# Two-layer graph network with top-p filtered attention over node tiles

A Trainium2 kernel in raw Bass, and a series of changes to it. Each change is traced through the code, then its result is given.

The kernel works on `T` tiles of 128 nodes: a first sweep casts and transposes the adjacency and aggregates features, a middle block normalises and projects queries and keys, and `diffusion_step` runs for each of two steps. In each step ScalarE forms a row of exponentials in `pb`, and VectorE's `search` brackets a threshold whose kept mass reaches `NUCLEUS` of the row. `take` then adds entries below the threshold eight at a time, and `settle` repeats it while GpSimd's `partition_all_reduce` reports an unsettled row. TensorE transposes and multiplies the masked rows, with its outputs in eight PSUM banks, and SP moves tiles to and from HBM. Semaphores order the engines: many buffers have two slots with counts per use, and `Chain` makes VectorE wait for the completion of its own dependent instructions.

## The inputs

The reference program's inputs, by name, type and shape:

~~~text
x: float32 [3327, 256]
adj: float32 [3327, 3327]
L0_gnn_W: float32 [256, 256]
L0_gnn_b: float32 [256]
L1_gnn_W1: float32 [256, 64]
L1_gnn_W2: float32 [64, 64]
L1_gnn_W3: float32 [256, 64]
L1_gnn_U1: float32 [2, 256, 256]
L1_gnn_U2: float32 [2, 256, 256]
L1_gnn_U3: float32 [2, 256, 256]
L1_gnn_gamma: float32 [256]
L1_gnn_beta: float32 [256]
~~~

## The kernel

This version passes the check below. Parts that the changes do not touch are left out, as marked.

~~~python
import math
import numpy as np
import concourse.bass as bass
from concourse import mybir
class Idx:
    def __init__(self, g, off, base=0):
        self.g, self.off, self.base = g, off, base
        self.static = isinstance(g, int)
        self.t = 2 * g + off
        self.n = 2 * g + (off + base)
        self.slot = off % 2
        self.use = g + (off + base) // 2
        self.use_here = g + off // 2
    def __add__(self, d):
        return Idx(self.g, self.off + d, self.base)
    def inside(self, tiles):
        return not self.static or 0 <= self.t < tiles
    def ring(self, per, c):
        s = per * (self.off + self.base) + c
        return s % 2, per * self.g + s // 2
def gnn_program(nc, x, adj, W, b, W1, W2, W3, U1, U2, U3, gamma, beta, out):
    f32, f16, i32 = mybir.dt.float32, mybir.dt.float16, mybir.dt.int32
    ALU, ACT, AX = mybir.AluOpType, mybir.ActivationFunctionType, mybir.AxisListType
    P = 128
    N, D = x.shape
    DA = W2.shape[0]
    KD = D // P
    T = -(-N // P)
    NP = T * P
    LAST = N - (T - 1) * P
    EPS = 1e-5
    SCALE = 1024.0
    NUCLEUS = 0.9
    CW = 512
    LCH = [(c, min(CW, N - c)) for c in range(0, N, CW)]
    TCH = [(c, min(4, T - c)) for c in range(0, T, 4)]
    HCH = [(c, min(8, T - c)) for c in range(0, T, 8)]
    NL, NT, NH = len(LCH), len(TCH), len(HCH)
    RANGE = math.log(N / (1 - NUCLEUS)) + 0.01
    SEARCH = ((5, 2, 2.5), (6, 3, 4.0))
    KMAX = 2 + max(b for b, _, _ in SEARCH)
    ROUNDS = (3, 8, -(-N // 8))
    LOOKS = len(ROUNDS)
    BIG = 2.0 ** 40
    TAKE = 6
    LINKS = [1 + 3 * b - 2 + 10 + 7 * n + 1 + TAKE for b, n, _ in SEARCH]
    adjT_d = nc.dram_tensor("adjT_d", [T, P, T * P], f16, kind="Internal").ap()
    q_d = nc.dram_tensor("q_d", [2, T, DA, P], f32, kind="Internal").ap()
    x1_d = nc.dram_tensor("x1_d", [P, T * D], f32, kind="Internal").ap()
    y_d = nc.dram_tensor("y_d", [T, P, D], f32, kind="Internal").ap()
    xa_d = nc.dram_tensor("xa_d", [T, P, D], f32, kind="Internal").ap()
    def sb(name, shape, dt):
        return nc.alloc_sbuf_tensor(name, shape, dt)
    sem_names = {}
    def sem(name):
        if name not in sem_names:
            sem_names[name] = nc.alloc_semaphore(name)
        return sem_names[name]
    def sem2(name):
        return [sem(f"{name}_{u}") for u in range(2)]
    regA = sb("regA", [P, T * D], f32)
    regB = sb("regB", [P, T * 2 * D], f32)
# ... lines 63 to 66 left out
    pb = [pb_all[:, u * NP:(u + 1) * NP] for u in range(2)]
    below = sb("below", [P, N + 8], f32)
    pt = [sb(f"pt{u}", [P, CW], f32) for u in range(2)]
    parts = regA[:, :].bitcast(f16).rearrange("p (t c) -> p t c", c=2 * D)
# ... lines 71 to 76 left out
    ident16 = sb("ident16", [P, P], f16)
    padone = sb("padone", [P, 1], f32)
    early = below[:, :]
    w_sb = early[:, 0:KD * D].rearrange("p (k d) -> p k d", d=D)
    b_bc = early[:, KD * D:(KD + 1) * D]
# ... lines 82 to 109 left out
    xf_sb = [sb(f"xf_sb{u}", [P, D], f32) for u in range(2)]
    xb_sb = [sb(f"xb_sb{u}", [P, D], f32) for u in range(2)]
    xo_sb = [sb(f"xo_sb{u}", [P, D], f32) for u in range(2)]
    xk_sb = sb("xk_sb", [P, D], f32)
    zt = sb("zt", [P, 6, P], f32)
    y_sb = [sb(f"y_sb{u}", [P, D], f32) for u in range(2)]
    qs = [sb(f"qs{u}", [P, P], f32) for u in range(2)]
    qo = sb("qo", [DA, P], f32)
    negmax = [sb(f"negmax{u}", [P, 1], f32) for u in range(2)]
    thr = [sb(f"thr{u}", [P, KMAX], f32) for u in range(2)]
    mass = [sb(f"mass{u}", [P, KMAX], f32) for u in range(2)]
    target = sb("target", [P, 1], f32)
    pad_target = sb("pad_target", [P, 1], f32)
    factor = sb("factor", [P, 1], f32)
    is_lo = sb("is_lo", [P, KMAX], f32)
    wk = sb("wk", [P, KMAX], f32)
    lo = sb("lo", [P, 2], f32)
    hi = sb("hi", [P, 2], f32)
    cur = sb("cur", [P, 2], f32)
    m_lo = sb("m_lo", [P, 1], i32)
    m_hi = sb("m_hi", [P, 1], i32)
    frac = sb("frac", [P, 4], f32)
    ones8 = sb("ones8", [P, 8], f32)
    top8 = sb("top8", [P, 8], f32)
    take8 = sb("take8", [P, 8], f32)
    run9 = sb("run9", [P, 9], f32)
    run8 = sb("run8", [P, 8], f32)
    unsettled = sb("unsettled", [P, 1], f32)
    any_un = sb("any_un", [P, LOOKS], f32)
    tick = sb("tick", [1, 1 + LOOKS], f32)
    pool_tick = sb("pool_tick", [P, LOOKS], f32)
    rkept = [sb(f"rkept{u}", [P, 1], f32) for u in range(2)]
    bank = [nc.alloc_psum_tensor(f"bank{i}", [P, CW], f32) for i in range(8)]
    def bank16(i):
        return bank[i][:, :].bitcast(f16)
    class Chain:
        def __init__(self, eng, name, base=0):
            self.eng, self.sem, self.base, self.count = eng, sem(name), base, 0
        def link(self, ins, hold=False):
            self.count += 1
            ins.then_inc(self.sem, 1)
            self.eng.wait_ge(self.sem, self.base + self.count)
            if hold:
                nc.vector.memset(tick[:, 0:1], 0.0)
    def layernorm_scalars(dve, call, scale):
        ch = Chain(dve, "ln_chain", base=7 * call)
        ch.link(nc.vector.tensor_scalar(ve[:, :], mv[:, :, 1], EPS, None, ALU.add))
        ch.eng.sem_inc(sem("ln_var"), 1)
        dve.wait_ge(sem("ln_sqrt"), call + 1)
        ch.link(nc.vector.reciprocal(sd[:, :], sd[:, :]))
        ch.link(nc.vector.tensor_tensor(lt[:, :], sd[:, :], sd[:, :], ALU.mult))
        ch.link(nc.vector.tensor_tensor(lt[:, :], lt[:, :], ve[:, :], ALU.mult))
        ch.link(nc.vector.tensor_scalar(lt[:, :], lt[:, :], -0.5 * scale, 1.5 * scale, ALU.mult, ALU.add))
        ch.link(nc.vector.tensor_tensor(ly[:, :, 0], sd[:, :], lt[:, :], ALU.mult))
        ch.link(nc.vector.tensor_tensor(lt[:, :], mv[:, :, 0], ly[:, :, 0], ALU.mult))
        nc.vector.tensor_scalar(lb[:, :, 0], lt[:, :], -1.0, None, ALU.mult).then_inc(sem("ln_ready"), 1)
    def layernorm_sqrt(act, call):
        act.wait_ge(sem("ln_var"), call + 1)
        nc.scalar.activation(sd[:, :], ve[:, :], ACT.Sqrt).then_inc(sem("ln_sqrt"), 1)
    def sweep(eng, first, loop_from, pairs, last, body, base=0):
        for i in range(first, loop_from):
            body(Idx(0, i, base))
        with eng.Fori(0, pairs) as g:
            for u in range(2):
                body(Idx(g, loop_from + u, base))
        for i in range(loop_from + 2 * pairs, last):
            body(Idx(0, i, base))
    def dyn(i):
        return i.t
    def adj_sweep(eng, body):
        sweep(eng, -2, 3, (T - 6) // 2, T + 1, body)
    def bc(v):
        return v.partition_broadcast(P)
    XH = T // 2
    with nc.Block() as block:
        @block.sync
        def _(sp):
# ... lines 187 to 198 left out
            def body(i):
                j = i + 2
                if j.inside(T):
                    sp.wait_ge(sem2("adj_in_free")[j.slot], j.use)
                    if j.static and j.t == T - 1:
                        for r0, r1 in ((0, even), (even, LAST)):
                            if r1 > r0:
                                sp.dma_start(adj_in[j.slot][r0:r1, 0:N], adj[(T - 1) * P + r0:(T - 1) * P + r1, :])\
                                    .then_inc(sem("adj_last_loaded"), 16)
                    else:
                        sp.dma_start(adj_in[j.slot][:, 0:N], adj_t[dyn(j)]).then_inc(sem2("adj_loaded")[j.slot], 16)
                if i.inside(T):
                    sp.wait_ge(sem2("at_ready")[i.slot], NH * (i.use + 1))
                    sp.dma_start(adjT_d[dyn(i)], at[i.slot][:, :, :].rearrange("p t c -> p (t c)"))\
                        .then_inc(sem2("at_stored")[i.slot], 16)
            adj_t = adj[0:(T - 1) * P, :].rearrange("(t p) n -> t p n", p=P)
            adj_sweep(sp, body)
            for u in range(2):
                sp.wait_ge(sem2("at_stored")[u], 16 * (T // 2))
        @block.gpsimd
        def _(pool):
            nc.gpsimd.memset(ident[:, :], 0.0).then_inc(sem("const_chain"), 1)
            nc.gpsimd.memset(padone[:, :], 1.0).then_inc(sem("const_chain"), 1)
            for u in range(2):
                nc.gpsimd.memset(adj_in[u][:, N:NP], 0.0).then_inc(sem("adj_pad"), 1)
            pool.wait_ge(sem("const_chain"), 2)
            nc.gpsimd.affine_select(out=ident[:, :], in_=ident[:, :], compare_op=ALU.not_equal, fill=1.0, base=0,
                                    pattern=[[-1, P]], channel_multiplier=1).then_inc(sem("const_chain"), 1)
            nc.gpsimd.affine_select(out=padone[:, :], in_=padone[:, :], compare_op=ALU.is_ge, fill=0.0, base=-LAST,
                                    pattern=[[0, 1]], channel_multiplier=1).then_inc(sem("consts"), 1)
            pool.wait_ge(sem("const_chain"), 3)
            nc.gpsimd.tensor_copy(ident16[:, :], ident[:, :]).then_inc(sem("consts"), 1)
            def low(i):
                pool.wait_ge(sem2("norm_hi")[i.slot], i.use + 1)
                nc.gpsimd.tensor_tensor(parts[:, i.t, D:2 * D], xo_sb[i.slot][:, :], parts[:, i.t, 0:D], ALU.subtract)\
                    .then_inc(sem2("norm_lo")[i.slot], 1)
            sweep(pool, 0, 2, T // 2 - 1, T, low)
        @block.scalar
        def _(act):
            layernorm_sqrt(act, 0)
            act.wait_ge(sem("ln_ready"), 1)
            def split(i):
                act.wait_ge(sem2("norm_lo")[i.slot], i.use)
                nc.scalar.activation(xo_sb[i.slot][:, :], x_all[:, i.t, :], ACT.Relu, bias=lb[:, i.t, :], scale=ly[:, i.t, :])\
                    .then_inc(sem2("normed")[i.slot], 1)
                act.wait_ge(sem2("normed")[i.slot], i.use + 1)
                nc.scalar.activation(parts[:, i.t, 0:D], xo_sb[i.slot][:, :], ACT.Copy).then_inc(sem2("norm_hi")[i.slot], 1)
# ... lines 246 to 251 left out
            def body(i):
                j = i + 2
                if j.inside(T):
                    if j.static and j.t == T - 1:
                        act.wait_ge(sem("adj_last_loaded"), 16 * (2 if LAST % 16 and LAST > 16 else 1))
                    else:
                        act.wait_ge(sem2("adj_loaded")[j.slot], 16 * (j.use + 1))
                    act.wait_ge(sem2("adj16_free")[j.slot], j.use)
                    nc.scalar.activation(adj16[j.slot], adj_in[j.slot], ACT.Copy, accum_out=rowsum[:, j.t, :])\
                        .then_inc(sem2("adj16_ready")[j.slot], 1)
                    act.wait_ge(sem2("adj16_ready")[j.slot], j.use + 1)
                    act.sem_inc(sem2("adj_in_free")[j.slot], 1)
                k = i + -1
                if k.inside(T):
                    act.wait_ge(sem("aggT_psum"), k.n + 1)
                    nc.scalar.activation(zt[:, 0:KD, :], bank[4][:, 0:KD * P].rearrange("p (k c) -> p k c", c=P), ACT.Copy,
                                         scale=1.0 / SCALE).then_inc(sem("aggT"), 1)
                if i.inside(T):
                    act.wait_ge(sem2("agg_psum")[i.slot], i.use + 1)
                    act.wait_ge(sem2("agg_sum")[i.slot], i.use)
                    nc.scalar.activation(t256[i.slot][:, 0, :], bank[2 + i.slot][:, D:2 * D], ACT.Copy)\
                        .then_inc(sem2("agg_lo")[i.slot], 1)
            adj_sweep(act, body)
        @block.vector
        def _(dve):
# ... lines 277 to 279 left out
            nc.vector.memset(colsum[:, :], 0.0).then_inc(sem("colsum"), 1)
            dve.wait_ge(sem("x_loaded"), 16 * (3 + (1 if LAST % 16 and LAST > 16 else 0)))
            with dve.Fori(0, T) as t:
                nc.vector.bn_stats(stats[:, t, :], x_all[:, t, :]).then_inc(sem("ln_stats"), 1)
# ... lines 284 to 289 left out
            def body(i):
                j = i + 1
                if j.inside(T):
                    dve.wait_ge(sem2("at_used")[j.slot], j.use)
                    dve.wait_ge(sem2("at_stored")[j.slot], 16 * j.use)
                    for c, (t0, n) in enumerate(HCH):
                        s, use = j.ring(NH, c)
                        dve.wait_ge(sem2("tr_psum")[s], use + 1)
                        nc.vector.tensor_copy(at[j.slot][:, t0:t0 + n, :],
                                              bank16(s)[:, 0:n * P].rearrange("p (t c) -> p t c", c=P))\
                            .then_inc(sem2("at_ready")[j.slot], 1)
                        dve.wait_ge(sem2("at_ready")[j.slot], NH * j.use + c + 1)
                        dve.sem_inc(sem2("tr_free")[s], 1)
                    cols = LAST if (j.static and j.t == T - 1) else P
                    dve.wait_ge(sem("colsum"), j.n + 1)
                    nc.vector.tensor_reduce(cs_tmp[:, :], at[j.slot][:, :, 0:cols], AX.X, ALU.add).then_inc(sem("cs_tmp"), 1)
                    dve.wait_ge(sem("cs_tmp"), j.n + 1)
                    nc.vector.tensor_tensor(colsum[:, :], colsum[:, :], cs_tmp[:, :], ALU.add).then_inc(sem("colsum"), 1)
                if i.inside(T):
                    dve.wait_ge(sem2("agg_lo")[i.slot], i.use + 1)
                    dve.wait_ge(sem2("agg_used")[i.slot], i.use)
                    nc.vector.tensor_tensor(xf_sb[i.slot][:, :], bank[2 + i.slot][:, 0:D], t256[i.slot][:, 0, :], ALU.add)\
                        .then_inc(sem2("agg_sum")[i.slot], 1)
                k = i + -1
                if k.inside(T):
                    dve.wait_ge(sem("hw_psum"), k.n + 1)
                    nc.vector.scalar_tensor_tensor(out=xa[:, k.t, :], in0=b_bc, scalar=rowsum[:, k.t, :],
                                                   in1=bank[5][:, 0:D], op0=ALU.mult, op1=ALU.add).then_inc(sem("hw_done"), 1)
            adj_sweep(dve, body)
            _ = ch
# ... lines 320 to 370 left out
    with nc.Block() as block:
# ... lines 372 to 377 left out
            def body(i):
                sp.wait_ge(sem2("q_out")[i.slot], i.use + 1)
                sp.dma_start(q_d[0, dyn(i)], qs[i.slot][0:DA, :]).then_inc(sem2("q_stored")[i.slot], 16)
# ... lines 381 to 386 left out
        def _(dve):
# ... lines 388 to 395 left out
            ch.link(nc.vector.tensor_reduce(ratio[:, :], lt[:, :], AX.X, ALU.max))
            nc.vector.tensor_scalar(ratio[:, :], ratio[:, :], 1.0, None, ALU.max).then_inc(sem("ratio"), 1)
            dve.wait_ge(sem("ratio_all"), 1)
            ch.link(nc.vector.reciprocal(kappa[:, :], ratio_all[:, :]))
            ch.link(nc.vector.tensor_scalar(rinv_s[:, :, 0], rinv[:, :, 0], 1.0 / SCALE, None, ALU.mult))
            ch.link(nc.vector.tensor_scalar(cinv_r[:, :, 0], cinv[:, :, 0], ratio_all[:, :], 1.0 / SCALE, ALU.mult, ALU.mult))
            with dve.Fori(0, T) as t:
                nc.vector.scalar_tensor_tensor(out=x_all[:, t, :], in0=xa[:, t, :], scalar=rdeg[:, t, :],
                                               in1=x_all[:, t, :], op0=ALU.mult, op1=ALU.add).then_inc(sem("x1"), 1)
            dve.wait_ge(sem("x1"), T)
            with dve.Fori(0, T) as t:
# ... lines 407 to 412 left out
            def body(i):
                dve.wait_ge(sem2("norm_hi")[i.slot], i.use + 1 + T // 2)
                nc.vector.scalar_tensor_tensor(out=parts[:, i.t, D:2 * D], in0=xo_sb[i.slot][:, :], scalar=SCALE,
                                               in1=parts[:, i.t, 0:D], op0=ALU.mult, op1=ALU.subtract)\
                    .then_inc(sem2("norm_lo")[i.slot], 1)
                dve.wait_ge(sem2("qk_psum")[i.slot], i.use + 1)
                dve.wait_ge(sem2("q_stored")[i.slot], 16 * i.use)
                nc.vector.tensor_copy(qs[i.slot][0:DA, :], bank[2 + i.slot][0:DA, 0:P]).then_inc(sem2("q_out")[i.slot], 1)
                nc.vector.tensor_copy(keys[0:DA, bass.ds(i.t * P, P)], bank[2 + i.slot][0:DA, P:2 * P])\
                    .then_inc(sem2("qk_done")[i.slot], 1)
            sweep(dve, 0, 2, T // 2 - 1, T, body)
        @block.gpsimd
        def _(pool):
            pool.wait_ge(sem("ratio"), 1)
            nc.gpsimd.partition_all_reduce(ratio_all[:, :], ratio[:, :], P, bass.bass_isa.ReduceOp.max).then_inc(sem("ratio_all"), 1)
            def body(i):
                pool.wait_ge(sem2("normed")[i.slot], i.use + 1 + T // 2)
                nc.gpsimd.tensor_copy(xa[:, i.t, :], xo_sb[i.slot][:, :]).then_inc(sem2("xa_copied")[i.slot], 1)
            sweep(pool, 0, 2, T // 2 - 1, T, body)
        @block.scalar
# ... lines 433 to 435 left out
            def body(i):
                act.wait_ge(sem2("xa_copied")[i.slot], i.use)
                act.wait_ge(sem2("norm_lo")[i.slot], i.use + T // 2)
                act.wait_ge(sem2("XT_psum")[i.slot], i.use)
                nc.scalar.activation(xo_sb[i.slot][:, :], x_all[:, i.t, :], ACT.Relu, bias=lb[:, i.t, :], scale=ly[:, i.t, :])\
                    .then_inc(sem2("normed")[i.slot], 1)
                act.wait_ge(sem2("normed")[i.slot], i.use + 1 + T // 2)
                nc.scalar.activation(parts[:, i.t, 0:D], xo_sb[i.slot][:, :], ACT.Copy, scale=SCALE).then_inc(sem2("norm_hi")[i.slot], 1)
                act.wait_ge(sem2("XT_psum")[i.slot], i.use + 1)
                act.wait_ge(sem2("qk_psum")[i.slot], i.use)
                nc.scalar.activation(t256[i.slot][:, 0, :], bank[i.slot][:, 0:D], ACT.Copy).then_inc(sem2("XT")[i.slot], 1)
# ... lines 447 to 449 left out
            def body(i):
                pe.wait_ge(sem2("normed")[i.slot], i.use + 1 + T // 2)
                pe.wait_ge(sem2("XT")[i.slot], i.use)
                for c in range(KD):
                    last = nc.tensor.transpose(bank[i.slot][:, c * P:(c + 1) * P], xo_sb[i.slot][:, c * P:(c + 1) * P], ident[:, :])
                last.then_inc(sem2("XT_psum")[i.slot], 1)
                pe.wait_ge(sem2("XT")[i.slot], i.use + 1)
                pe.wait_ge(sem2("qk_done")[i.slot], i.use)
                for n, w in enumerate((wq_sb, w3_sb)):
                    for c in range(KD):
                        last = nc.tensor.matmul(bank[2 + i.slot][0:DA, n * P:(n + 1) * P], w[:, c, :],
                                                t256[i.slot][:, 0, c * P:(c + 1) * P], start=(c == 0), stop=(c == KD - 1))
                last.then_inc(sem2("qk_psum")[i.slot], 1)
            sweep(pe, 0, 2, T // 2 - 1, T, body)
    def diffusion_step(s):
        first = s == 0
        row = slice(s * DA, (s + 1) * DA)
        def S(name):
            return sem(f"step_{name}")
        def S2(name):
            return sem2(f"step_{name}")
        def step_sweep(eng, body):
            sweep(eng, -1, 3, (T - 4) // 2, T + 1, body, base=s * T)
        with nc.Block() as block:
            @block.sync
            def _(sp):
# ... lines 476 to 479 left out
                def body(i):
                    j, k = i + 1, i + -1
                    if j.inside(T):
                        sp.wait_ge(S2("at_used")[j.slot], j.use)
                        sp.dma_start(at[j.slot][:, :, :].rearrange("p t c -> p (t c)"), adjT_d[dyn(j)])\
                            .then_inc(S2("at_loaded")[j.slot], 16)
                    if j.inside(T):
                        sp.wait_ge(S2("logits_done")[j.slot], NL * j.use)
                        sp.dma_start(qs[j.slot][row, :], q_d[s, dyn(j)]).then_inc(S2("q_loaded")[j.slot], 16)
                    if not first and i.inside(T):
                        sp.wait_ge(S2("y_done")[i.slot], i.use)
                        sp.dma_start(y_sb[i.slot][:, :], y_d[dyn(i)]).then_inc(S2("y_loaded")[i.slot], 16)
                    if first and k.inside(T):
                        sp.wait_ge(S("qk_done"), k.n + 1)
                        sp.dma_start(q_d[1, dyn(k)], qo[:, :]).then_inc(S("qo_stored"), 16)
                        sp.wait_ge(S2("xo")[k.slot], k.use + 1)
                        sp.dma_start(xa_d[dyn(k)], xo_sb[k.slot][:, :]).then_inc(S2("xo_stored")[k.slot], 16)
                        sp.wait_ge(S2("y_done")[k.slot], k.use + 1)
                        sp.dma_start(y_d[dyn(k)], y_sb[k.slot][:, :]).then_inc(S2("y_stored")[k.slot], 16)
                step_sweep(sp, body)
                if first:
                    sp.wait_ge(S("qo_stored"), 16 * T)
                    for u in range(2):
                        sp.wait_ge(S2("xo_stored")[u], 16 * (T // 2))
                        sp.wait_ge(S2("y_stored")[u], 16 * (T // 2))
            @block.gpsimd
            def _(pool):
                if first:
                    for u in range(2):
                        nc.gpsimd.memset(pb[u][:, N:NP], 0.0).then_inc(S("p_pad"), 1)
                def body(i):
                    j, k = i + 1, i + -1
                    if j.inside(T):
                        pool.wait_ge(S2("at_loaded")[j.slot], 16 * (j.use + 1))
                        nc.gpsimd.tensor_tensor(at[j.slot][:, j.t, :], at[j.slot][:, j.t, :], ident16[:, :], ALU.add)\
                            .then_inc(S2("st_ready")[j.slot], 1)
                    if i.inside(T):
                        for n in range(LOOKS):
                            pool.wait_ge(S("unsettled"), LOOKS * i.n + n + 1)
                            nc.gpsimd.tensor_tensor(pool_tick[:, n:n + 1], padone[:, :], padone[:, :], ALU.add)
                            nc.gpsimd.partition_all_reduce(any_un[:, n:n + 1], unsettled[:, :], P, bass.bass_isa.ReduceOp.max)\
                                .then_inc(S("any_un"), 1)
                    if first and k.inside(T):
                        pool.wait_ge(S2("fb_hi")[k.slot], 3 * (k.use + 1))
                        nc.gpsimd.tensor_tensor(parts_fb[:, k.t, D:2 * D], xf_sb[k.slot][:, :], parts_fb[:, k.t, 0:D], ALU.subtract)\
                            .then_inc(S2("fb_lo")[k.slot], 1)
                        nc.gpsimd.tensor_tensor(parts_fb[:, k.t, 3 * D:4 * D], xk_sb[:, :], parts_fb[:, k.t, 2 * D:3 * D], ALU.subtract)\
                            .then_inc(S2("fb_lo")[k.slot], 1)
                step_sweep(pool, body)
            @block.scalar
            def _(act):
                def body(i):
                    j, k = i + 1, i + -1
                    if k.inside(T):
# ... lines 534 to 547 left out
                        nc.scalar.activation(zt[:, 0:4, :].rearrange("p k c -> p (k c)"), bank[7][:, :], ACT.Copy,
                                             scale=(1.0 / SCALE if first else 1.0)).then_inc(S("fbT"), 1)
                        act.wait_ge(S("px_psum"), k.n + 1)
                        act.wait_ge(S2("xoT_psum_of")[k.slot], k.use)
# ... lines 552 to 555 left out
                    if j.inside(T):
                        act.wait_ge(S("p_pad"), 2)
                        act.wait_ge(S2("p_used")[j.slot], j.use)
                        for c, (c0, w) in enumerate(LCH):
# ... lines 560 to 562 left out
                            act.wait_ge(S2("logits_done")[j.slot], NL * j.use + c + 1)
                            act.sem_inc(S2("logits_free")[sl], 1)
                    if k.inside(T):
                        act.wait_ge(S("xoT_psum"), k.n + 1)
                        nc.scalar.activation(zt[:, 4:6, :].rearrange("p k c -> p (k c)"), bank[7][:, 0:D], ACT.Copy).then_inc(S("xoT"), 1)
                    if i.inside(T):
                        act.wait_ge(S("sx_psum"), i.n + 1)
                        if first:
                            for n, sc in enumerate((rinv, cinv)):
                                nc.scalar.activation(t256[i.slot][:, n, :], bank[5][:, D:2 * D], ACT.Copy, scale=sc[:, i.t, :])\
                                    .then_inc(S2("sx_lo")[i.slot], 1)
                        else:
                            for n, sc in enumerate((rinv_s, cinv_r)):
                                nc.scalar.activation(t256[i.slot][:, n, :], bank[5 + n][:, D:2 * D], ACT.Copy, scale=sc[:, i.t, :])\
                                    .then_inc(S2("sx_lo")[i.slot], 1)
                    if first and k.inside(T):
                        act.wait_ge(S("z_psum"), k.n + 1)
                        r1 = slice(DA, 2 * DA)
                        act.wait_ge(S("qo_stored"), 16 * k.n)
                        nc.scalar.activation(qo[:, :], bank[7][0:DA, D:D + P], ACT.Copy)
                        nc.scalar.activation(keys[r1, bass.ds(k.t * P, P)], bank[7][0:DA, D + P:D + 2 * P], ACT.Copy)\
                            .then_inc(S("qk_done"), 1)
                    if j.inside(T):
                        act.wait_ge(S2("negmax")[j.slot], j.use + 1)
                        nc.scalar.activation(pb[j.slot][:, 0:N], pb[j.slot][:, 0:N], ACT.Exp, bias=negmax[j.slot][:, :],
                                             accum_out=mass[j.slot][:, 0:1]).then_inc(S2("p_ready")[j.slot], 1)
                step_sweep(act, body)
            @block.vector
            def _(dve):
                bisections, interpolations, aim = SEARCH[s]
                K = 2 + bisections
                if first:
                    nc.vector.memset(ones8[:, :], 1.0)
                    for u in range(2):
                        for c, v in ((0, math.exp(-RANGE)), (1, 1.0 + 1e-6), (2, math.exp(-RANGE / 2))):
                            nc.vector.memset(thr[u][:, c:c + 1], v)
                        nc.vector.memset(mass[u][:, 1:2], 0.0)
                    nc.vector.tensor_scalar(pad_target[:, :], padone[:, :], -4.0 * BIG, None, ALU.mult)
                    last = nc.vector.memset(below[:, N:N + 8], 0.0)
                    last.then_inc(S("search_consts"), 1)
                    dve.wait_ge(S("search_consts"), 1)
                def evaluate(ch, p, t, m):
                    ch.link(nc.vector.scalar_tensor_tensor(out=below[:, 0:N], in0=p, scalar=t, in1=p,
                                                           op0=ALU.is_ge, op1=ALU.mult, accum_out=m))
                def narrow(ch, p, last=False):
                    evaluate(ch, p, cur[:, 0:1], cur[:, 1:2])
                    nc.vector.tensor_scalar(m_lo[:, :], cur[:, 1:2], target[:, :], None, ALU.is_ge)
                    ch.link(nc.vector.tensor_scalar(m_hi[:, :], cur[:, 1:2], target[:, :], None, ALU.is_lt), hold=True)
                    nc.vector.copy_predicated(lo[:, :], m_lo[:, :].to_broadcast([P, 2]), cur[:, :])
                    ch.link(nc.vector.copy_predicated(hi[:, :], m_hi[:, :].to_broadcast([P, 2]), cur[:, :]), hold=last)
                def search(i):
                    p, th, ms = pb[i.slot][:, 0:N], thr[i.slot], mass[i.slot]
                    ch = Chain(dve, "step_search", base=i.t * LINKS[s] + sum(LINKS[:s]) * T)
                    dve.wait_ge(S2("p_ready")[i.slot], i.use + 1)
                    if i.static and i.t == T - 1:
                        ch.link(nc.vector.tensor_scalar(target[:, :], ms[:, 0:1], NUCLEUS, pad_target[:, :], ALU.mult, ALU.add))
                    else:
                        ch.link(nc.vector.tensor_scalar(target[:, :], ms[:, 0:1], NUCLEUS, None, ALU.mult))
                    for e in range(bisections):
                        evaluate(ch, p, th[:, 2 + e:3 + e], ms[:, 2 + e:3 + e])
                        if e < bisections - 1:
                            d = RANGE / 2 ** (e + 2)
                            up, down = math.exp(d), math.exp(-d)
                            ch.link(nc.vector.tensor_scalar(factor[:, :], ms[:, 2 + e:3 + e], target[:, :], up - down, ALU.is_ge, ALU.mult))
                            ch.link(nc.vector.scalar_tensor_tensor(out=th[:, 3 + e:4 + e], in0=factor[:, :], scalar=down,
                                                                   in1=th[:, 2 + e:3 + e], op0=ALU.add, op1=ALU.mult))
                    t, m, f, w = th[:, 0:K], ms[:, 0:K], is_lo[:, 0:K], wk[:, 0:K]
                    ch.link(nc.vector.tensor_scalar(f, m, target[:, :], None, ALU.is_ge))
                    ch.link(nc.vector.tensor_tensor(w, f, t, ALU.mult))
                    ch.link(nc.vector.tensor_reduce(lo[:, 0:1], w, AX.X, ALU.max))
                    ch.link(nc.vector.scalar_tensor_tensor(out=w, in0=f, scalar=BIG, in1=t, op0=ALU.mult, op1=ALU.add))
                    ch.link(nc.vector.tensor_reduce(hi[:, 0:1], w, AX.X, ALU.min))
                    ch.link(nc.vector.scalar_tensor_tensor(out=w, in0=f, scalar=-BIG, in1=m, op0=ALU.mult, op1=ALU.add))
                    ch.link(nc.vector.tensor_reduce(hi[:, 1:2], w, AX.X, ALU.max))
                    ch.link(nc.vector.tensor_scalar(w, f, -BIG, BIG, ALU.mult, ALU.add))
                    ch.link(nc.vector.tensor_tensor(w, w, m, ALU.add))
                    ch.link(nc.vector.tensor_reduce(lo[:, 1:2], w, AX.X, ALU.min))
                    for e in range(interpolations):
                        nc.vector.tensor_tensor(frac[:, 0:1], lo[:, 1:2], hi[:, 1:2], ALU.subtract)
                        ch.link(nc.vector.scalar_tensor_tensor(out=frac[:, 1:2], in0=hi[:, 0:1], scalar=-aim, in1=target[:, :],
                                                               op0=ALU.mult, op1=ALU.add))
                        nc.vector.tensor_scalar(frac[:, 1:2], frac[:, 1:2], hi[:, 1:2], 0.0, ALU.subtract, ALU.max)
                        nc.vector.tensor_tensor(frac[:, 2:3], hi[:, 0:1], lo[:, 0:1], ALU.subtract)
                        ch.link(nc.vector.reciprocal(frac[:, 0:1], frac[:, 0:1]))
                        ch.link(nc.vector.scalar_tensor_tensor(out=frac[:, 3:4], in0=frac[:, 1:2], scalar=frac[:, 0:1], in1=frac[:, 2:3],
                                                               op0=ALU.mult, op1=ALU.mult))
                        ch.link(nc.vector.tensor_tensor(cur[:, 0:1], hi[:, 0:1], frac[:, 3:4], ALU.subtract))
                        narrow(ch, p)
                    nc.vector.tensor_copy(run9[:, 0:1], hi[:, 1:2])
                    dve.wait_ge(S("any_un"), LOOKS * i.n)
                    ch.link(nc.vector.scalar_tensor_tensor(out=below[:, 0:N], in0=p, scalar=hi[:, 0:1], in1=p,
                                                           op0=ALU.is_lt, op1=ALU.mult), hold=True)
                    take(ch)
                    dve.sem_inc(S("unsettled"), 1)
                    assert ch.count == LINKS[s], ch.count
                def take(ch):
                    ch.link(nc.vector.max(top8[:, :], below[:, :]))
                    ch.link(nc.vector.tensor_tensor_scan(run9[:, 1:9], ones8[:, :], top8[:, :], run9[:, 0:1], ALU.mult, ALU.add))
                    ch.link(nc.vector.scalar_tensor_tensor(out=take8[:, :], in0=run9[:, 0:8], scalar=target[:, :], in1=top8[:, :],
                                                           op0=ALU.is_lt, op1=ALU.mult))
                    ch.link(nc.vector.tensor_tensor_scan(run8[:, :], ones8[:, :], take8[:, :], run9[:, 0:1], ALU.mult, ALU.add))
                    nc.vector.tensor_copy(run9[:, 0:1], run8[:, 7:8])
                    ch.link(nc.vector.tensor_scalar(unsettled[:, :], run8[:, 7:8], target[:, :], None, ALU.is_lt), hold=True)
                    ch.link(nc.vector.match_replace(below[:, :], take8[:, :], below[:, :], 0.0), hold=True)
                def look(i, n):
                    dve.wait_ge(S("any_un"), LOOKS * i.n + n)
                    nc.vector.memset(tick[:, n:n + 1], 0.0)
                    return dve.value_load(any_un[0:1, n - 1:n].bitcast(i32))
                def settle(i, level=0):
                    links = TAKE * ROUNDS[level]
                    done = S(f"settle_{level}")
                    with dve.If(look(i, level + 1) > 0):
                        with dve.Fori(0, ROUNDS[level]) as g:
                            take(Chain(dve, f"step_settle_{level}", base=links * i.n + TAKE * g))
                        if level + 1 < LOOKS:
                            dve.sem_inc(S("unsettled"), 1)
                            settle(i, level + 1)
                    with dve.Else():
                        dve.sem_inc(done, links)
                        for deeper in range(level + 1, LOOKS):
                            dve.sem_inc(S("unsettled"), 1)
                            dve.sem_inc(S(f"settle_{deeper}"), TAKE * ROUNDS[deeper])
                def body(i):
                    j, k = i + 1, i + -1
                    if i.inside(T):
                        search(i)
                    if j.inside(T):
                        dve.wait_ge(S2("logits_done")[j.slot], NL * (j.use + 1))
                        nc.vector.tensor_reduce(negmax[j.slot][:, :], pb[j.slot][:, 0:N], AX.X, ALU.max, negate=True)\
                            .then_inc(S2("negmax")[j.slot], 1)
                    if i.inside(T):
                        settle(i)
                        dve.wait_ge(S2("xo")[i.slot], i.use)
                        nc.vector.reciprocal(rkept[i.slot][:, :], run9[:, 0:1])
                        p = pb[i.slot][:, 0:N]
                        nc.vector.tensor_tensor(p, p, below[:, 0:N], ALU.subtract).then_inc(S2("masked")[i.slot], 1)
                        dve.wait_ge(S2("sx_lo")[i.slot], 2 * (i.use + 1))
                        if first:
                            dve.wait_ge(S2("fb_lo")[i.slot], 2 * i.use)
                        dve.wait_ge(S2("fbT_psum_of")[i.slot], i.use)
                        for n, (dst, sc) in enumerate(((xf_sb, rinv if first else rinv_s), (xb_sb, cinv if first else cinv_r))):
                            nc.vector.scalar_tensor_tensor(out=dst[i.slot][:, :], in0=bank[5 if first else 5 + n][:, 0:D],
                                                           scalar=sc[:, i.t, :], in1=t256[i.slot][:, n, :],
                                                           op0=ALU.mult, op1=ALU.add).then_inc(S2("xfb")[i.slot], 1)
                    if k.inside(T):
                        dve.wait_ge(S("z_psum"), k.n + 1)
                        if first:
                            dve.wait_ge(S("qk_done"), k.n + 1)
                            dve.wait_ge(S2("y_stored")[k.slot], 16 * k.use)
                            nc.vector.tensor_tensor(y_sb[k.slot][:, :], bank[7][:, 0:D], xa[:, k.t, :], ALU.add).then_inc(S2("y_done")[k.slot], 1)
                        else:
                            dve.wait_ge(S2("y_loaded")[k.slot], 16 * (k.use_here + 1))
                            nc.vector.tensor_tensor(yall[:, k.t, :], bank[7][:, 0:D], y_sb[k.slot][:, :], ALU.add).then_inc(S2("y_done")[k.slot], 1)
                step_sweep(dve, body)
            @block.tensor
            def _(pe):
# ... lines 719 to 721 left out
                def body(i):
                    j, k = i + 1, i + -1
                    if k.inside(T):
                        pe.wait_ge(S2("masked")[k.slot], k.use + 1)
                        pe.wait_ge(S("p_pad"), 2)
                        def transposes(c):
                            t0, n = TCH[c]
                            sl, use = k.ring(NT, c)
                            pe.wait_ge(S2("pt")[sl], use)
                            for t in range(n):
                                last = nc.tensor.transpose(bank[2 + sl][:, t * P:(t + 1) * P],
                                                           pb[k.slot][:, (t0 + t) * P:(t0 + t + 1) * P], ident[:, :])
                            last.then_inc(S2("pt_psum")[sl], 1)
                        def product(c):
                            t0, n = TCH[c]
                            sl, use = k.ring(NT, c)
                            pe.wait_ge(S2("pt")[sl], use + 1)
                            for t in range(n):
                                last = nc.tensor.matmul(bank[4][:, 0:D], pt[sl][:, t * P:(t + 1) * P], xa[:, t0 + t, :],
                                                        start=(t0 + t == 0), stop=(t0 + t == T - 1))
                            last.then_inc(S2("pt_used")[sl], 1)
# ... lines 743 to 749 left out
                        pe.wait_ge(S2("pt_used")[sl], use + 1)
                        pe.sem_inc(S2("p_used")[k.slot], 1)
                        pe.sem_inc(S("px_psum"), 1)
                        pe.wait_ge(S2("xfb")[k.slot], 2 * (k.use + 1))
# ... lines 754 to 802 left out
    with nc.Block() as block:
        @block.sync
        def _(sp):
# ... lines 806 to 808 left out
            def body(i):
                sp.wait_ge(sem2("o_done")[i.slot], i.use + 1)
                sp.dma_start(out_t[dyn(i)], xo_sb[i.slot][:, :]).then_inc(sem2("o_stored")[i.slot], 16)
# ... lines 812 to 816 left out
            for r0, r1 in ((0, even), (even, LAST)):
                if r1 > r0:
                    sp.dma_start(out[(T - 1) * P + r0:(T - 1) * P + r1, :], xo_sb[i.slot][r0:r1, :]).then_inc(sem("o_last_stored"), 16)
            sp.wait_ge(sem("o_last_stored"), 16 * (2 if LAST % 16 and LAST > 16 else 1))
            sp.wait_ge(sem2("o_stored")[0], 16 * (T // 2))
            sp.wait_ge(sem2("o_stored")[1], 16 * (T // 2 - 1))
        @block.scalar
        def _(act):
            layernorm_sqrt(act, 2)
            act.wait_ge(sem("ln_ready"), 3)
            def body(i):
                act.wait_ge(sem2("o_done")[i.slot], i.use)
                nc.scalar.activation(xf_sb[i.slot][:, :], yall[:, i.t, :], ACT.Identity, bias=lb[:, i.t, :], scale=ly[:, i.t, :])\
                    .then_inc(sem2("normed")[i.slot], 1)
            sweep(act, 0, 2, T // 2 - 1, T, body)
        @block.vector
        def _(dve):
# ... lines 834 to 841 left out
            def body(i):
                ch = Chain(dve, "out_chain", base=2 * i.n)
                dve.wait_ge(sem2("normed")[i.slot], i.use + 1 + T)
                ch.link(nc.vector.tensor_tensor(xb_sb[i.slot][:, :], xf_sb[i.slot][:, :], gamma_bc, ALU.mult))
                ch.link(nc.vector.tensor_tensor(xb_sb[i.slot][:, :], xb_sb[i.slot][:, :], beta_bc, ALU.add))
                dve.wait_ge(sem2("o_stored")[i.slot], 16 * i.use)
                nc.vector.tensor_tensor(xo_sb[i.slot][:, :], xb_sb[i.slot][:, :], xa[:, i.t, :], ALU.add).then_inc(sem2("o_done")[i.slot], 1)
            sweep(dve, 0, 2, T // 2 - 1, T, body)
_INS = ["x", "adj", "L0_gnn_W", "L0_gnn_b", "L1_gnn_W1", "L1_gnn_W2", "L1_gnn_W3",
        "L1_gnn_U1", "L1_gnn_U2", "L1_gnn_U3", "L1_gnn_gamma", "L1_gnn_beta"]
def kernel(**inputs):
# ... lines 853 to 858 left out
    for name in _INS:
        a = _np.ascontiguousarray(inputs[name])
        arrays[f"in_{name}_dram"] = a
        args.append(nc.dram_tensor(f"in_{name}_dram", a.shape, _mybir.dt.from_np(a.dtype), kind="ExternalInput").ap())
    o = nc.dram_tensor("out_0_dram", inputs["x"].shape, _mybir.dt.float32, kind="ExternalOutput").ap()
# ... lines 864 to 867 left out
~~~

## The check

Each version is built for the chip and then run in the instruction-level simulator with its race detector on. The run must end, and the outputs must be finite and agree with the reference within bounds. A version can fail by a data race (a PSUM bank conflict among them), a semaphore race, a deadlock, NaN or inf, wrong values, a read of memory that it has not written, or a refusal by the build. The simulator fills memory that was never written with NaN and refuses most reads of bytes that still belong to an earlier tile.

## Change 1, to the kernel above

~~~diff
--- before.py
+++ after.py
@@ -614,10 +614,7 @@
                     p, th, ms = pb[i.slot][:, 0:N], thr[i.slot], mass[i.slot]
                     ch = Chain(dve, "step_search", base=i.t * LINKS[s] + sum(LINKS[:s]) * T)
                     dve.wait_ge(S2("p_ready")[i.slot], i.use + 1)
-                    if i.static and i.t == T - 1:
-                        ch.link(nc.vector.tensor_scalar(target[:, :], ms[:, 0:1], NUCLEUS, pad_target[:, :], ALU.mult, ALU.add))
-                    else:
-                        ch.link(nc.vector.tensor_scalar(target[:, :], ms[:, 0:1], NUCLEUS, None, ALU.mult))
+                    ch.link(nc.vector.tensor_scalar(target[:, :], ms[:, 0:1], NUCLEUS, None, ALU.mult))
                     for e in range(bisections):
                         evaluate(ch, p, th[:, 2 + e:3 + e], ms[:, 2 + e:3 + e])
                         if e < bisections - 1:
~~~

The change drops the last-tile branch in `search`, so `target` is always `NUCLEUS` times the row mass and `pad_target` is written without a reader. Two things are to be checked: whether the padding rows of the last tile reach a finite result in `search` and `settle` without altering the real rows, and whether `step_search` advances by `LINKS[s]` on every tile.

`padone` is 1 only on partitions from `LAST` upward, so the dropped arm altered the target of padding rows alone. Such a row is now searched like a real one. `ACT.Exp` covers all 128 partitions of `pb[j.slot][:, 0:N]` with each row's own `negmax`, so with finite logits the largest entry is 1 and the total mass is at least 1. Column 0 of `mass` is that total, above `target`; column 1 is 0, below it. A `lo` and a `hi` therefore exist, and the mass difference that goes through `reciprocal` is positive.

Padding rows may make `settle` run further rounds; its last level takes up to 8 entries in each of `-(-N // 8)` rounds, enough for any row. In a real row already at `target`, `is_lt` gives a zero `take8`, so `run9[:, 0:1]` and `below` keep their values. The Trainium skill's VectorE page states that the partition lanes are independent.

Each arm held one link, and one arm remains. The sums are 1+13+10+14+1+6 = 45 and 1+16+10+21+1+6 = 55, equal to `LINKS` on every tile.

Verdict: it passes the check.

Result: the version passed the check.

## Change 2, on top of change 1

~~~diff
--- before.py
+++ after.py
@@ -39,9 +39,10 @@
     RANGE = math.log(N / (1 - NUCLEUS)) + 0.01
     SEARCH = ((5, 2, 2.5), (6, 3, 4.0))
     KMAX = 2 + max(b for b, _, _ in SEARCH)
-    ROUNDS = (3, 8, -(-N // 8))
-    LOOKS = len(ROUNDS)
+    ROUNDS = 3
+    ALL_ROUNDS = -(-N // 8)
     BIG = 2.0 ** 40
+    SETTLE = 6 * ROUNDS
     TAKE = 6
     LINKS = [1 + 3 * b - 2 + 10 + 7 * n + 1 + TAKE for b, n, _ in SEARCH]
     adjT_d = nc.dram_tensor("adjT_d", [T, P, T * P], f16, kind="Internal").ap()
@@ -119,7 +120,6 @@
     thr = [sb(f"thr{u}", [P, KMAX], f32) for u in range(2)]
     mass = [sb(f"mass{u}", [P, KMAX], f32) for u in range(2)]
     target = sb("target", [P, 1], f32)
-    pad_target = sb("pad_target", [P, 1], f32)
     factor = sb("factor", [P, 1], f32)
     is_lo = sb("is_lo", [P, KMAX], f32)
     wk = sb("wk", [P, KMAX], f32)
@@ -135,9 +135,9 @@
     run9 = sb("run9", [P, 9], f32)
     run8 = sb("run8", [P, 8], f32)
     unsettled = sb("unsettled", [P, 1], f32)
-    any_un = sb("any_un", [P, LOOKS], f32)
-    tick = sb("tick", [1, 1 + LOOKS], f32)
-    pool_tick = sb("pool_tick", [P, LOOKS], f32)
+    any_un = sb("any_un", [P, 1], f32)
+    tick = sb("tick", [1, 1], f32)
+    pool_tick = sb("pool_tick", [P, 1], f32)
     rkept = [sb(f"rkept{u}", [P, 1], f32) for u in range(2)]
     bank = [nc.alloc_psum_tensor(f"bank{i}", [P, CW], f32) for i in range(8)]
     def bank16(i):
@@ -150,7 +150,7 @@
             ins.then_inc(self.sem, 1)
             self.eng.wait_ge(self.sem, self.base + self.count)
             if hold:
-                nc.vector.memset(tick[:, 0:1], 0.0)
+                nc.vector.memset(tick[:, :], 0.0)
     def layernorm_scalars(dve, call, scale):
         ch = Chain(dve, "ln_chain", base=7 * call)
         ch.link(nc.vector.tensor_scalar(ve[:, :], mv[:, :, 1], EPS, None, ALU.add))
@@ -514,10 +514,10 @@
                         nc.gpsimd.tensor_tensor(at[j.slot][:, j.t, :], at[j.slot][:, j.t, :], ident16[:, :], ALU.add)\
                             .then_inc(S2("st_ready")[j.slot], 1)
                     if i.inside(T):
-                        for n in range(LOOKS):
-                            pool.wait_ge(S("unsettled"), LOOKS * i.n + n + 1)
-                            nc.gpsimd.tensor_tensor(pool_tick[:, n:n + 1], padone[:, :], padone[:, :], ALU.add)
-                            nc.gpsimd.partition_all_reduce(any_un[:, n:n + 1], unsettled[:, :], P, bass.bass_isa.ReduceOp.max)\
+                        for n in range(2):
+                            pool.wait_ge(S("unsettled"), 2 * i.n + n + 1)
+                            nc.gpsimd.tensor_tensor(pool_tick[:, :], padone[:, :], padone[:, :], ALU.add)
+                            nc.gpsimd.partition_all_reduce(any_un[:, :], unsettled[:, :], P, bass.bass_isa.ReduceOp.max)\
                                 .then_inc(S("any_un"), 1)
                     if first and k.inside(T):
                         pool.wait_ge(S2("fb_hi")[k.slot], 3 * (k.use + 1))
@@ -596,8 +596,7 @@
                     for u in range(2):
                         for c, v in ((0, math.exp(-RANGE)), (1, 1.0 + 1e-6), (2, math.exp(-RANGE / 2))):
                             nc.vector.memset(thr[u][:, c:c + 1], v)
-                        nc.vector.memset(mass[u][:, 1:2], 0.0)
-                    nc.vector.tensor_scalar(pad_target[:, :], padone[:, :], -4.0 * BIG, None, ALU.mult)
+                        last = nc.vector.memset(mass[u][:, 1:2], 0.0)
                     last = nc.vector.memset(below[:, N:N + 8], 0.0)
                     last.then_inc(S("search_consts"), 1)
                     dve.wait_ge(S("search_consts"), 1)
@@ -646,7 +645,7 @@
                         ch.link(nc.vector.tensor_tensor(cur[:, 0:1], hi[:, 0:1], frac[:, 3:4], ALU.subtract))
                         narrow(ch, p)
                     nc.vector.tensor_copy(run9[:, 0:1], hi[:, 1:2])
-                    dve.wait_ge(S("any_un"), LOOKS * i.n)
+                    dve.wait_ge(S("any_un"), 2 * i.n)
                     ch.link(nc.vector.scalar_tensor_tensor(out=below[:, 0:N], in0=p, scalar=hi[:, 0:1], in1=p,
                                                            op0=ALU.is_lt, op1=ALU.mult), hold=True)
                     take(ch)
@@ -662,23 +661,27 @@
                     ch.link(nc.vector.tensor_scalar(unsettled[:, :], run8[:, 7:8], target[:, :], None, ALU.is_lt), hold=True)
                     ch.link(nc.vector.match_replace(below[:, :], take8[:, :], below[:, :], 0.0), hold=True)
                 def look(i, n):
-                    dve.wait_ge(S("any_un"), LOOKS * i.n + n)
-                    nc.vector.memset(tick[:, n:n + 1], 0.0)
-                    return dve.value_load(any_un[0:1, n - 1:n].bitcast(i32))
-                def settle(i, level=0):
-                    links = TAKE * ROUNDS[level]
-                    done = S(f"settle_{level}")
-                    with dve.If(look(i, level + 1) > 0):
-                        with dve.Fori(0, ROUNDS[level]) as g:
-                            take(Chain(dve, f"step_settle_{level}", base=links * i.n + TAKE * g))
-                        if level + 1 < LOOKS:
-                            dve.sem_inc(S("unsettled"), 1)
-                            settle(i, level + 1)
+                    dve.wait_ge(S("any_un"), 2 * i.n + n)
+                    nc.vector.memset(tick[:, :], 0.0)
+                    return dve.value_load(any_un[0:1, 0:1].bitcast(i32))
+                def settle(i):
+                    once = sem("step_settle")
+                    with dve.If(look(i, 1) > 0):
+                        ch = Chain(dve, "step_settle", base=SETTLE * i.n)
+                        for _ in range(ROUNDS):
+                            take(ch)
+                        dve.sem_inc(S("unsettled"), 1)
+                        with dve.If(look(i, 2) > 0):
+                            with dve.Fori(0, ALL_ROUNDS) as g:
+                                inner = Chain(dve, "step_settle_all", base=ALL_ROUNDS * TAKE * i.n + TAKE * g)
+                                take(inner)
+                        with dve.Else():
+                            dve.sem_inc(sem("step_settle_all"), ALL_ROUNDS * TAKE)
+                        assert ch.count == SETTLE, ch.count
                     with dve.Else():
-                        dve.sem_inc(done, links)
-                        for deeper in range(level + 1, LOOKS):
-                            dve.sem_inc(S("unsettled"), 1)
-                            dve.sem_inc(S(f"settle_{deeper}"), TAKE * ROUNDS[deeper])
+                        dve.sem_inc(once, SETTLE)
+                        dve.sem_inc(sem("step_settle_all"), ALL_ROUNDS * TAKE)
+                        dve.sem_inc(S("unsettled"), 1)
                 def body(i):
                     j, k = i + 1, i + -1
                     if i.inside(T):
~~~

The change replaces the recursive three-level `settle` with two levels, shrinks `any_un`, `tick` and `pool_tick` to one column each, and removes `pad_target`. Two things are to be checked: whether each `value_load` of `any_un` completes before the next `partition_all_reduce` overwrites that column, and whether every path through `settle` adds equal counts to `unsettled`, `step_settle` and `step_settle_all`.

The second `partition_all_reduce` of a tile waits for `unsettled` at `2 * i.n + 2`. The increment that reaches it sits inside both arms of `dve.If(look(i, 1) > 0)`, and the arm is chosen from the loaded value, so the load is over first. The next tile's reduction needs a further increment from the next `search`, after this tile's last look.

With the increment in `search`, each path adds 2 to `unsettled` per tile, 18 to `step_settle` and `ALL_ROUNDS * TAKE` to `step_settle_all`. The counts agree.

`tick` is now one element, and both `link` and `look` write `tick[:, :]`. `take` ends with the `match_replace` link and `hold=True`: VectorE waits for `match_replace`, then issues the memset, which increments nothing. `search` raises `unsettled`, the `negmax` reduction is issued, and `look(i, 1)` waits for `any_un` and writes `tick` again. That wait reaches back through GpSimd to an increment by VectorE's sequencer, which covers the chained instructions but not the completion of the trailing memset. The two writes of one element are unordered. Both store 0.0, so a chip would lose nothing.

Verdict: it fails with a data race.

Result: the version failed with a data race.

~~~text
RaceCondition: Single-core race (core 0)
WRITE(tick) without proper synchronization with prior op WRITE(tick) which is DVE instruction #519, but this WRITE is only synchronized with DVE instructions through #518.
Prior Instruction I-2830 : DVE Memset wait:S[step_search]>=45 out=[dt.float32@tick_set:[[1, 1], [1, 1]]] mode=Const constant=0 
Current Instruction I-2835 : DVE Memset wait:S[step_any_un]>=1 out=[dt.float32@tick_set:[[1, 1], [1, 1]]] mode=Const constant=0 
~~~

## Change 3, to the kernel above

~~~diff
--- before.py
+++ after.py
@@ -596,9 +596,7 @@
                     for u in range(2):
                         for c, v in ((0, math.exp(-RANGE)), (1, 1.0 + 1e-6), (2, math.exp(-RANGE / 2))):
                             nc.vector.memset(thr[u][:, c:c + 1], v)
-                        nc.vector.memset(mass[u][:, 1:2], 0.0)
-                    nc.vector.tensor_scalar(pad_target[:, :], padone[:, :], -4.0 * BIG, None, ALU.mult)
-                    last = nc.vector.memset(below[:, N:N + 8], 0.0)
+                        last = nc.vector.memset(mass[u][:, 1:2], 0.0)
                     last.then_inc(S("search_consts"), 1)
                     dve.wait_ge(S("search_consts"), 1)
                 def evaluate(ch, p, t, m):
~~~

The change deletes the instruction that fills `pad_target` and the memset of `below[:, N:N + 8]`, and hangs the `search_consts` increment on the last `mass` memset. Two things are to be checked: whether `below[:, N:N + 8]` holds zeros when `take` reads all of `below`, and whether `pad_target` is written before `search` adds it on the last tile.

`below` has `N + 8` columns. In the Vector block of `diffusion_step`, `evaluate` writes `below[:, 0:N]`, and so does the `is_lt` fill at the end of `search`. The deleted memset was that block's write of the last eight columns before `take`. `take` opens with `nc.vector.max(top8[:, :], below[:, :])`, which reads all `N + 8`. `match_replace` writes the full width, but it is the sixth link of `take` and `max` the first. On the first tile of the first step, `max` therefore reads eight columns per partition that were not prepared for it. On a chip any leftover there could enter `top8` and be counted as mass.

`pad_target` loses its writer as well, while `search` still adds it under `if i.static and i.t == T - 1:`. That is a second read of unwritten memory, but it belongs to the last tile. The first tile takes the other arm and reaches its `max` long before, so `below` is met first. The `search_consts` increment still happens once and its wait passes.

Verdict: it reads memory that it has not written, or goes out of bounds.

Result: the version read memory that it had not written, or went out of bounds.

~~~text
RuntimeError: Attempt to read data for sbuf tensor below (id: 13) accessed memory that's partially uninitialized
~~~

## Change 4, on top of change 1

~~~diff
--- before.py
+++ after.py
@@ -39,9 +39,10 @@
     RANGE = math.log(N / (1 - NUCLEUS)) + 0.01
     SEARCH = ((5, 2, 2.5), (6, 3, 4.0))
     KMAX = 2 + max(b for b, _, _ in SEARCH)
-    ROUNDS = (3, 8, -(-N // 8))
-    LOOKS = len(ROUNDS)
+    ROUNDS = 3
+    ALL_ROUNDS = -(-N // 8)
     BIG = 2.0 ** 40
+    SETTLE = 6 * ROUNDS
     TAKE = 6
     LINKS = [1 + 3 * b - 2 + 10 + 7 * n + 1 + TAKE for b, n, _ in SEARCH]
     adjT_d = nc.dram_tensor("adjT_d", [T, P, T * P], f16, kind="Internal").ap()
@@ -119,7 +120,6 @@
     thr = [sb(f"thr{u}", [P, KMAX], f32) for u in range(2)]
     mass = [sb(f"mass{u}", [P, KMAX], f32) for u in range(2)]
     target = sb("target", [P, 1], f32)
-    pad_target = sb("pad_target", [P, 1], f32)
     factor = sb("factor", [P, 1], f32)
     is_lo = sb("is_lo", [P, KMAX], f32)
     wk = sb("wk", [P, KMAX], f32)
@@ -135,9 +135,9 @@
     run9 = sb("run9", [P, 9], f32)
     run8 = sb("run8", [P, 8], f32)
     unsettled = sb("unsettled", [P, 1], f32)
-    any_un = sb("any_un", [P, LOOKS], f32)
-    tick = sb("tick", [1, 1 + LOOKS], f32)
-    pool_tick = sb("pool_tick", [P, LOOKS], f32)
+    any_un = sb("any_un", [P, 1], f32)
+    tick = sb("tick", [1, 3], f32)
+    pool_tick = sb("pool_tick", [P, 1], f32)
     rkept = [sb(f"rkept{u}", [P, 1], f32) for u in range(2)]
     bank = [nc.alloc_psum_tensor(f"bank{i}", [P, CW], f32) for i in range(8)]
     def bank16(i):
@@ -514,10 +514,10 @@
                         nc.gpsimd.tensor_tensor(at[j.slot][:, j.t, :], at[j.slot][:, j.t, :], ident16[:, :], ALU.add)\
                             .then_inc(S2("st_ready")[j.slot], 1)
                     if i.inside(T):
-                        for n in range(LOOKS):
-                            pool.wait_ge(S("unsettled"), LOOKS * i.n + n + 1)
-                            nc.gpsimd.tensor_tensor(pool_tick[:, n:n + 1], padone[:, :], padone[:, :], ALU.add)
-                            nc.gpsimd.partition_all_reduce(any_un[:, n:n + 1], unsettled[:, :], P, bass.bass_isa.ReduceOp.max)\
+                        for n in range(2):
+                            pool.wait_ge(S("unsettled"), 2 * i.n + n + 1)
+                            nc.gpsimd.tensor_tensor(pool_tick[:, :], padone[:, :], padone[:, :], ALU.add)
+                            nc.gpsimd.partition_all_reduce(any_un[:, :], unsettled[:, :], P, bass.bass_isa.ReduceOp.max)\
                                 .then_inc(S("any_un"), 1)
                     if first and k.inside(T):
                         pool.wait_ge(S2("fb_hi")[k.slot], 3 * (k.use + 1))
@@ -596,8 +596,7 @@
                     for u in range(2):
                         for c, v in ((0, math.exp(-RANGE)), (1, 1.0 + 1e-6), (2, math.exp(-RANGE / 2))):
                             nc.vector.memset(thr[u][:, c:c + 1], v)
-                        nc.vector.memset(mass[u][:, 1:2], 0.0)
-                    nc.vector.tensor_scalar(pad_target[:, :], padone[:, :], -4.0 * BIG, None, ALU.mult)
+                        last = nc.vector.memset(mass[u][:, 1:2], 0.0)
                     last = nc.vector.memset(below[:, N:N + 8], 0.0)
                     last.then_inc(S("search_consts"), 1)
                     dve.wait_ge(S("search_consts"), 1)
@@ -646,9 +645,9 @@
                         ch.link(nc.vector.tensor_tensor(cur[:, 0:1], hi[:, 0:1], frac[:, 3:4], ALU.subtract))
                         narrow(ch, p)
                     nc.vector.tensor_copy(run9[:, 0:1], hi[:, 1:2])
-                    dve.wait_ge(S("any_un"), LOOKS * i.n)
                     ch.link(nc.vector.scalar_tensor_tensor(out=below[:, 0:N], in0=p, scalar=hi[:, 0:1], in1=p,
                                                            op0=ALU.is_lt, op1=ALU.mult), hold=True)
+                    dve.wait_ge(S("any_un"), 2 * i.n)
                     take(ch)
                     dve.sem_inc(S("unsettled"), 1)
                     assert ch.count == LINKS[s], ch.count
@@ -662,23 +661,27 @@
                     ch.link(nc.vector.tensor_scalar(unsettled[:, :], run8[:, 7:8], target[:, :], None, ALU.is_lt), hold=True)
                     ch.link(nc.vector.match_replace(below[:, :], take8[:, :], below[:, :], 0.0), hold=True)
                 def look(i, n):
-                    dve.wait_ge(S("any_un"), LOOKS * i.n + n)
+                    dve.wait_ge(S("any_un"), 2 * i.n + n)
                     nc.vector.memset(tick[:, n:n + 1], 0.0)
-                    return dve.value_load(any_un[0:1, n - 1:n].bitcast(i32))
-                def settle(i, level=0):
-                    links = TAKE * ROUNDS[level]
-                    done = S(f"settle_{level}")
-                    with dve.If(look(i, level + 1) > 0):
-                        with dve.Fori(0, ROUNDS[level]) as g:
-                            take(Chain(dve, f"step_settle_{level}", base=links * i.n + TAKE * g))
-                        if level + 1 < LOOKS:
-                            dve.sem_inc(S("unsettled"), 1)
-                            settle(i, level + 1)
+                    return dve.value_load(any_un[0:1, 0:1].bitcast(i32))
+                def settle(i):
+                    once = sem("step_settle")
+                    with dve.If(look(i, 1) > 0):
+                        ch = Chain(dve, "step_settle", base=SETTLE * i.n)
+                        for _ in range(ROUNDS):
+                            take(ch)
+                        dve.sem_inc(S("unsettled"), 1)
+                        with dve.If(look(i, 2) > 0):
+                            with dve.Fori(0, ALL_ROUNDS) as g:
+                                inner = Chain(dve, "step_settle_all", base=ALL_ROUNDS * TAKE * i.n + TAKE * g)
+                                take(inner)
+                        with dve.Else():
+                            dve.sem_inc(sem("step_settle_all"), ALL_ROUNDS * TAKE)
+                        assert ch.count == SETTLE, ch.count
                     with dve.Else():
-                        dve.sem_inc(done, links)
-                        for deeper in range(level + 1, LOOKS):
-                            dve.sem_inc(S("unsettled"), 1)
-                            dve.sem_inc(S(f"settle_{deeper}"), TAKE * ROUNDS[deeper])
+                        dve.sem_inc(once, SETTLE)
+                        dve.sem_inc(sem("step_settle_all"), ALL_ROUNDS * TAKE)
+                        dve.sem_inc(S("unsettled"), 1)
                 def body(i):
                     j, k = i + 1, i + -1
                     if i.inside(T):
~~~

The change makes `settle` two-level with one-column `any_un` and `pool_tick`, removes `pad_target`, and moves the `any_un` wait in `search` to just before `take`. Two things are to be checked: whether that wait orders the pool's last read of `unsettled` before `take` rewrites it, and whether each `value_load` of `any_un` precedes the `partition_all_reduce` that overwrites it.

GpSimd reads `unsettled` twice per tile, and each `partition_all_reduce` adds 1 to `any_un` on completion. All reads for the earlier tiles are over when `any_un` reaches `2 * i.n`. The moved wait asks for that count before `take`, whose fifth link rewrites `unsettled`; the `is_lt` fill that now precedes the wait writes only `below`. Inside `settle`, `look` waits for `2 * i.n + 1` before the three rounds and `2 * i.n + 2` before the `ALL_ROUNDS` loop, so those rewrites are ordered too.

The second reduction needs `unsettled` at `2 * i.n + 2`. That increment lies inside both arms of the `If` that tests the first loaded value, so the load precedes the overwrite. The next tile's first reduction needs the next `search`, issued after this tile's last look has branched.

Every path adds 18 to `step_settle`, `ALL_ROUNDS * TAKE` to `step_settle_all` and, with `search`, 2 to `unsettled`. `tick` has three columns: `link` writes column 0, `look` columns 1 and 2, so a hold and the following look touch different elements.

Verdict: it passes the check.

Result: the version passed the check.

## Change 5, on top of change 4

~~~diff
--- before.py
+++ after.py
@@ -648,6 +648,7 @@
                     ch.link(nc.vector.scalar_tensor_tensor(out=below[:, 0:N], in0=p, scalar=hi[:, 0:1], in1=p,
                                                            op0=ALU.is_lt, op1=ALU.mult), hold=True)
                     dve.wait_ge(S("any_un"), 2 * i.n)
+                    nc.vector.memset(tick[:, :], 0.0)
                     take(ch)
                     dve.sem_inc(S("unsettled"), 1)
                     assert ch.count == LINKS[s], ch.count
~~~

The change inserts a memset of all three columns of `tick` in `search`, between the wait on `any_un` and the call to `take`. Two things are to be checked: whether this write is ordered against the `tick` memsets in `link` and `look`, and whether `step_search` still advances by exactly `LINKS[s]` with this instruction outside the chain.

The fill of `below[:, 0:N]` is linked with `hold=True`. `link` attaches an increment to the fill, waits for it, and only then issues `nc.vector.memset(tick[:, 0:1], 0.0)`, which increments nothing. The following lines are the wait on `any_un` and the new memset of all three columns. `any_un` is raised by GpSimd's reductions for earlier tiles; on the first tile the wait asks for 0 and passes at once. On later tiles the count answers increments issued before this hold. So nothing between the two memsets of column 0 reports that the first has finished, and they are unordered.

Columns 1 and 2 were last written, if at all, on an earlier tile, and this tile's chained waits come between. A chip would not be harmed in column 0: both writes store 0.0.

The new memset is not passed to `ch.link` and has no `then_inc`. The counts stay 1+13+10+14+1+6 = 45 for the first step and 55 for the second, equal to `LINKS`. The unordered pair of writes to `tick` remains a data race.

Verdict: it fails with a data race.

Result: the version failed with a data race.

~~~text
RaceCondition: Single-core race (core 0)
WRITE(tick) without proper synchronization with prior op WRITE(tick) which is DVE instruction #510, but this WRITE is only synchronized with DVE instructions through #509.
Prior Instruction I-2814 : DVE Memset wait:S[step_search]>=39 out=[dt.float32@tick_set:[[3, 1], [1, 1]]] mode=Const constant=0 
Current Instruction I-2816 : DVE Memset wait:S[step_any_un]>=0 out=[dt.float32@tick_set:[[3, 1], [1, 3]]] mode=Const constant=0 
~~~

## Change 6, on top of change 4

~~~diff
--- before.py
+++ after.py
@@ -597,7 +597,6 @@
                         for c, v in ((0, math.exp(-RANGE)), (1, 1.0 + 1e-6), (2, math.exp(-RANGE / 2))):
                             nc.vector.memset(thr[u][:, c:c + 1], v)
                         last = nc.vector.memset(mass[u][:, 1:2], 0.0)
-                    last = nc.vector.memset(below[:, N:N + 8], 0.0)
                     last.then_inc(S("search_consts"), 1)
                     dve.wait_ge(S("search_consts"), 1)
                 def evaluate(ch, p, t, m):
@@ -645,9 +644,9 @@
                         ch.link(nc.vector.tensor_tensor(cur[:, 0:1], hi[:, 0:1], frac[:, 3:4], ALU.subtract))
                         narrow(ch, p)
                     nc.vector.tensor_copy(run9[:, 0:1], hi[:, 1:2])
+                    dve.wait_ge(S("any_un"), 2 * i.n)
                     ch.link(nc.vector.scalar_tensor_tensor(out=below[:, 0:N], in0=p, scalar=hi[:, 0:1], in1=p,
                                                            op0=ALU.is_lt, op1=ALU.mult), hold=True)
-                    dve.wait_ge(S("any_un"), 2 * i.n)
                     take(ch)
                     dve.sem_inc(S("unsettled"), 1)
                     assert ch.count == LINKS[s], ch.count
~~~

The change removes the memset of `below[:, N:N + 8]` and moves the `any_un` wait in `search` ahead of the instruction that fills `below[:, 0:N]`. Two things are to be checked: whether the wait in its new place still orders the pool's reads of `unsettled` before `take` rewrites it, and whether `below[:, N:N + 8]` holds zeros when `take` reads all of `below`.

GpSimd's reads of `unsettled` for the earlier tiles are counted by `any_un`, two per tile, so `2 * i.n` means all of them are over. The wait now stands before the `is_lt` fill, and `take` follows that fill on the same engine. `unsettled` is rewritten by the fifth link of `take`, later than both, and the fill itself touches only `below[:, 0:N]`. The order of read before rewrite holds in the new place.

`below` is `N + 8` columns wide. In the Vector block of `diffusion_step`, `evaluate` and the fill both write columns 0 to `N - 1`, and the removed memset wrote the remaining eight. The first link of `take` is `nc.vector.max(top8[:, :], below[:, :])`, over the whole width. `match_replace` also writes the whole width, yet it is the sixth link of the same `take`, so on the first tile it comes five links too late.

The `max` of the first tile in the first step therefore reads eight columns per partition left without their zeros. On a chip, leftovers there could rank in `top8` and be added to `run9`.

Verdict: it reads memory that it has not written, or goes out of bounds.

Result: the version read memory that it had not written, or went out of bounds.

~~~text
RuntimeError: Attempt to read data for sbuf tensor below (id: 13) accessed memory that's partially uninitialized
~~~
